# A change to a kernel

A Trainium2 kernel in raw Bass. Each change is traced through the code before it is run; then its result is given, and at the end why.

## The inputs

From the reference program:

~~~python
kernel_name = 'mk_gnn_preln_d1_gnn_r8_615f7c'
~~~

The reference program's inputs, by name, type and shape:

~~~text
x: float32 [1250, 768]
src: int32 [20000]
dst: int32 [20000]
edge_type_34: int32 [20000]
L0_gnn_W_rel: float32 [34, 768, 768]
L0_gnn_W_root: float32 [768, 768]
L0_gnn_b_rgcn: float32 [768]
L0_gnn_W_gcn: float32 [768, 768]
L0_gnn_b_gcn: float32 [768]
~~~

## The kernel

This version passes the check below. Parts that the changes do not touch are left out, as marked.

~~~python
import concourse.bass as bass
from concourse import mybir
from contextlib import ExitStack
def relational_gnn_kernel(
    nc: bass.Bass,
    x: bass.AP,
    src: bass.AP,
    dst: bass.AP,
    edge_type: bass.AP,
    W_rel: bass.AP,
    W_root: bass.AP,
    b_rgcn: bass.AP,
    W_gcn: bass.AP,
    b_gcn: bass.AP,
    out: bass.AP,
):
    f32, f32r, f16, i32 = mybir.dt.float32, mybir.dt.float32r, mybir.dt.float16, mybir.dt.int32
    ALU = mybir.AluOpType
    ACT = mybir.ActivationFunctionType
    AX = mybir.AxisListType
    P = 128
    N, D = x.shape
    E = src.shape[0]
    R = W_rel.shape[0]
    ND, NB = 125, 10
    EP, ET = 125, 160
    assert ND * NB == N and EP * ET == E
    KC = D // P
    HALF = D // 2
    BANK = 512
    G = R + NB
    MSG_TILES = (E + R * P) // P
    U = 6
    AGG_TILES = -(-((E + NB * (P - 1)) // P) // U) * U
    TW = 192
    assert MSG_TILES % 2 == 0 and max(MSG_TILES, AGG_TILES) < TW
    LAYERS = R + 2
    WN = KC * D
    EPS = 1e-5
    EARLY = 2
    COLS = ET // (NB - EARLY)
    assert COLS * (NB - EARLY) == ET
    SURE_PAIRS = ET // 2
    assert 2 * SURE_PAIRS <= MSG_TILES and ET % 2 == 0 and (MSG_TILES - 2 * SURE_PAIRS) % NB == 0
    AGG_GROUPS = AGG_TILES // U
    SURE_GROUPS = -(-E // (U * P))
    LAYER, BLK, TOTAL, END = range(4)
    h_dram = nc.dram_tensor("h_rows", (N, D), f32, kind="Internal").ap()
    msg_dram = nc.dram_tensor("message_rows", (MSG_TILES * P, D), f32, kind="Internal").ap()
    inv_dram = nc.dram_tensor("inverse_counts", (N * R, 1), f32, kind="Internal").ap()
    xw_dram = nc.dram_tensor("xw_rows", (N, D), f32, kind="Internal").ap()
    def nodes(ap):
        return ap.rearrange("(b d) f -> d b f", b=NB)
    def weights(ap):
        return ap.rearrange("(c p) n -> p c n", c=KC)
    with ExitStack() as ctx:
        def sb(name, shape, dt):
            return ctx.enter_context(nc.sbuf_tensor(name, shape, dt))
        def sem(name):
            return ctx.enter_context(nc.semaphore(name))
        ring_at = -(-nc.sbuf_base // 32) * 32
        sb("ring_memory", [P, 5 * WN], f32)
        free_at = [ring_at + 8 * WN]
        def placed(name, shape, dt, size):
            here = free_at[0]
            free_at[0] += -(-size // 32) * 32
            assert free_at[0] <= ring_at + 16 * WN
            return nc.alloc_sbuf_tensor_at(name, shape, dt, offset=here)
        wr = nc.alloc_sbuf_tensor_at("w_ring", [P, 2, 2, KC, D], f32r, offset=ring_at)
        wraw = nc.alloc_sbuf_tensor_at("w_raw", [P, KC, D], f32, offset=ring_at + 16 * WN)
        rows6 = wraw
        xt = sb("x_nodes", [ND, NB, D], f32)
        acc = sb("acc", [ND, NB, D], f32)
# ... lines 74 to 76 left out
        ysb = [sb(f"y_out{u}", [P, D], f32) for u in range(2)]
        idx_src = sb("idx_src", [P, TW], i32)
        idx_cell = sb("idx_cell", [P, TW], i32)
        idx_msg = sb("idx_msg", [P, TW], i32)
# ... lines 81 to 90 left out
        part_f = sb("part_f", [P, 1], f32)
        idxbuf = [sb(f"idxbuf{u}", [P, 1], i32) for u in range(U)]
        cellbuf = [sb(f"cellbuf{u}", [P, 1], i32) for u in range(2)]
        invbuf = [sb(f"invbuf{u}", [P, 1], f32) for u in range(2)]
        selector = [sb(f"selector{u}", [P, P], f32) for u in range(3)]
        psT = [ctx.enter_context(nc.psum_tensor(f"psT{u}", [P, 2 * BANK], f32)) for u in range(2)]
        psY = [ctx.enter_context(nc.psum_tensor(f"psY{u}", [P, 2 * BANK], f32)) for u in range(2)]
        def tview(u, m):
            return psT[u][:, 0:D].rearrange("p (c m) -> p c m", c=KC)[:, :, 0:m]
        def product_view(bank, m):
            return bank[0:m, :].rearrange("p (h n) -> p h n", h=2)[:, :, 0:HALF]
        def yview(u, m):
            return product_view(psY[u], m)
        def agg_psum(n):
            bank = (psY[0], psY[1], psT[0])[n]
            return bank[0:ND, :].rearrange("p (h n) -> p h n", h=2)[:, :, 0:HALF]
        def halves(ap):
            return ap.rearrange("p (h n) -> p h n", h=2)
# ... lines 109 to 122 left out
        s_tables2 = sem("dst_tables_ready")
        s_inv, s_invst = sem("inverse_ready"), sem("inverse_stored")
        s_deg, s_sdeg = sem("degree_ready"), sem("sqrt_degree_ready")
        s_tables = sem("tables_ready")
        s_rowi, s_celli = sem("row_index_copied"), sem("cell_index_copied")
        s_xb, s_rb = sem("x_plus_bias"), sem("root_plus_bias")
        s_rows = [sem(f"rows_gathered{u}") for u in range(2)]
        s_invg = [sem(f"inverse_gathered{u}") for u in range(2)]
        s_T, s_hi, s_lo = sem("tile_transposed"), sem("tile_hi"), sem("tile_lo")
        s_prod, s_evac = sem("tile_product"), sem("tile_evacuated")
        s_yst = [sem(f"messages_stored{u}") for u in range(2)]
        s_g6 = [[sem(f"agg{ph}_gathered{u}") for u in range(U)] for ph in range(2)]
        s_ai = [sem(f"agg{ph}_index") for ph in range(2)]
        s_sel = [sem(f"agg{ph}_selector") for ph in range(2)]
        s_ap = [sem(f"agg{ph}_product") for ph in range(2)]
        s_aa = [sem(f"agg{ph}_added") for ph in range(2)]
        s_passed = sem("waits_passed")
        s_xw, s_xwst = sem("xw_ready"), sem("xw_stored")
        s_fin, s_out = sem("out_ready"), sem("out_stored")
        s_self = sem("start_sums_ready")
        prep = ctx.enter_context(ExitStack())
        def tmp(name, shape, dt):
            return prep.enter_context(nc.sbuf_tensor(name, shape, dt))
        edges_i = placed("edges_i", [EP, 3, ET], i32, 12 * ET)
        src_f, dst_f, rel_f, blk_f, dp1_f, cell_f = (
            placed(name, [EP, ET], f32, 4 * ET) for name in ("src_f", "dst_f", "rel_f", "blk_f", "dp1_f", "cell_f"))
        scan_at = free_at[0]
        scan = placed("group_scan", [EP, G * ET], mybir.dt.int16, 2 * G * ET)
        hot = placed("group_onehot", [EP, G, ET], mybir.dt.int16, 2 * G * ET)
        pos_at = free_at[0]
        pos_f = placed("pos_f", [EP, 2, ET], f32, 8 * ET)
        pos_i = placed("pos_i", [EP, 2, ET], i32, 8 * ET)
        DEEP = COLS // 2
        distance = rows[1][0:EP, :].bitcast(f16)[:, 0:DEEP * P].rearrange("p (k n) -> p k n", k=DEEP)
# ... lines 157 to 183 left out
        oh_c = [placed(f"oh_c{u}", [EP, NB * R], f16, 2 * NB * R) for u in range(DEEP)]
        assert free_at[0] <= pos_at
        oh_lo2 = [tmp(f"oh_lo2{u}", [EP, P], f16) for u in range(2)]
        oh_m2 = [tmp(f"oh_m2{u}", [EP, 3, AGG_TILES], f16) for u in range(2)]
        word = tmp("table_words", [P, 5, TW], i32)
        cnt = tmp("cell_counts", [ND, NB, R], f32)
        inv = tmp("inverse", [ND, NB, R], f32)
        deg = tmp("degree", [ND, 3, NB], f32)
        block = ctx.enter_context(nc.Block())
        def static_view(t):
            return t[:, :, :].rearrange("p c n -> p (c n)")
        def first_pair(j):
            return isinstance(j, int) and j == 0
        def every_pair(eng, pair, between=None):
            pair(0)
            with eng.Fori(1, SURE_PAIRS) as j:
                pair(j)
            if between:
                between()
            total = tiles_done(eng)
            with eng.Fori(SURE_PAIRS, MSG_TILES // 2) as j:
                with eng.If(2 * j < total):
                    pair(j)
        def layer_of(eng, t):
            word = eng.value_load(ctrl[0:1, LAYER, bass.ds(t, 1)], min_val=0, max_val=4 * R - 1)
            return word // 4, (word // 2) % 2, word % 2
        def tiles_done(eng):
            return eng.value_load(ctrl[0:1, TOTAL, 0:1], min_val=2 * SURE_PAIRS, max_val=MSG_TILES)
        def later_groups(eng, group):
            with eng.Fori(1, SURE_GROUPS) as j:
                group(j)
            total = dst_tiles_done(eng)
            with eng.Fori(SURE_GROUPS, AGG_GROUPS) as j:
                with eng.If(U * j < total):
                    group(j)
        def dst_tiles_done(eng):
            return eng.value_load(ctrl[0:1, TOTAL, 1:2], min_val=U * SURE_GROUPS, max_val=AGG_TILES)
        def tiles_to_end(eng, b):
            if b == NB - 1:
                return dst_tiles_done(eng)
            return eng.value_load(ctrl[0:1, END, b:b + 1], min_val=1, max_val=AGG_TILES)
        @block.sync
        def _(sp):
            for n, a in enumerate((src, dst, edge_type)):
                sp.dma_start(edges_i[:, n, :], a.rearrange("(p t) -> p t", p=EP)).then_inc(s_edges, 16)
            sp.dma_start(xt[:, :, :], nodes(x)).then_inc(s_x, 16)
            sp.dma_start(wraw[:, :, :], weights(W_root)).then_inc(s_wload, 16)
            sp.dma_start(brow, b_rgcn.partition_broadcast(ND)).then_inc(s_bias, 16)
            sp.dma_start(bgcn, b_gcn.partition_broadcast(ND)).then_inc(s_bias, 16)
            def load_relation(r):
                sp.wait_ge(s_wlo, 2 * r + 2)
                sp.wait_ge(s_whi, 2 * r + 2)
                sp.dma_start(wraw[:, :, :],
                             W_rel[bass.ds(r, 1), :, :].rearrange("o (c p) n -> p (o c) n", c=KC)
                             ).then_inc(s_wload, 16)
            load_relation(0)
            sp.wait_ge(s_zero, 1)
            part = (MSG_TILES - 2 * SURE_PAIRS) // NB * P
            spare = part * D // (P * P)
            for b in range(NB):
                sp.wait_ge(s_hst, 16 * (b + 1))
                at = 2 * SURE_PAIRS * P + b * part
                sp.dma_start(msg_dram[at:at + part, :].rearrange("r (k d) -> (r k) d", d=P)
                             .rearrange("(n p) d -> p n d", p=P),
                             selector[0][:, :].unsqueeze(1).broadcast_to((P, spare, P))).then_inc(s_fill, 16)
            with sp.Fori(1, R) as r:
                load_relation(r)
            sp.wait_ge(s_wlo, 2 * R + 2)
            sp.wait_ge(s_whi, 2 * R + 2)
            sp.dma_start(wraw[:, :, :], weights(W_gcn)).then_inc(s_wload, 16)
            for b in range(NB):
                sp.wait_ge(s_xw, b + 1)
                sp.dma_start(xw_dram[b * ND:(b + 1) * ND, :], acc[:, b, :]).then_inc(s_xwst, 16)
            for b in range(NB):
                sp.wait_ge(s_fin, b + 1)
                sp.dma_start(out[b * ND:(b + 1) * ND, :], acc[:, b, :]).then_inc(s_out, 16)
            sp.wait_ge(s_out, 16 * NB)
        @block.gpsimd
        def _(pool):
            nc.gpsimd.iota(iota_i[:, :], [[1, R * NB]], base=0, channel_multiplier=0).then_inc(s_iota, 1)
            nc.gpsimd.iota(part_i[:, :], [[0, 1]], base=0, channel_multiplier=1).then_inc(s_iota, 1)
            nc.gpsimd.memset(selector[0][:, :], 0.0).then_inc(s_zero, 1)
            for n in range(2):
                cs = slice(n * KC // 2, (n + 1) * KC // 2)
                pool.wait_ge(s_whi, n + 1)
                nc.gpsimd.tensor_tensor(wr[:, 0, 1, cs, :], wraw[:, cs, :], wr[:, 0, 0, cs, :].bitcast(f32),
                                        ALU.subtract).then_inc(s_wlo, 1)
            pool.wait_ge(s_bias, 32)
            for b in range(NB):
                pool.wait_ge(s_h, b + 1)
                nc.gpsimd.tensor_tensor(xt[:, b, :], xt[:, b, :], bgcn, ALU.add).then_inc(s_xb, 1)
                pool.wait_ge(s_dev, b + 1)
                nc.gpsimd.tensor_tensor(acc[:, b, :], acc[:, b, :], brow, ALU.add).then_inc(s_rb, 1)
            pool.wait_ge(s_tables, 1)
            pool.wait_ge(s_hst, 16 * NB)
            def gather_h(t, u):
                nc.gpsimd.tensor_copy(idxbuf[u][:, :], idx_src[:, bass.ds(t, 1)]).then_inc(s_rowi, 1)
                pool.wait_ge(s_rowi, t + 1)
                pool.sem_inc(s_passed)
                nc.gpsimd.indirect_dma_start(
                    rows[u][:, :], None, h_dram,
                    bass.IndirectOffsetOnAxis(idxbuf[u][:, 0:1], 0)).then_inc(s_rows[u], 16)
            def gather_inverse(t, u):
                nc.gpsimd.tensor_copy(cellbuf[u][:, :], idx_cell[:, bass.ds(t, 1)]).then_inc(s_celli, 1)
                pool.wait_ge(s_celli, t + 1)
                pool.sem_inc(s_passed)
                nc.gpsimd.indirect_dma_start(
                    invbuf[u][:, :], None, inv_dram,
                    bass.IndirectOffsetOnAxis(cellbuf[u][:, 0:1], 0)).then_inc(s_invg[u], 16)
            def pair(j):
                for u in range(2):
                    pool.wait_ge(s_T, 2 * j + (u + 1))
                    gather_h(2 * j + (u + 2), u)
                    if not first_pair(j):
                        pool.wait_ge(s_evac, 2 * j + (u - 1))
                        pool.sem_inc(s_passed)
                    gather_inverse(2 * j + u, u)
            for u in range(2):
                gather_h(u, u)
            pool.wait_ge(s_invst, 16)
            pool.wait_ge(s_fill, 16 * NB)
            every_pair(pool, pair)
            def gather_rows(ph, w, u, index, table):
                nc.gpsimd.tensor_copy(idxbuf[u][:, :], index[:, bass.ds(w, 1)]).then_inc(s_ai[ph], 1)
                pool.wait_ge(s_ai[ph], w + 1)
                pool.sem_inc(s_passed)
                nc.gpsimd.indirect_dma_start(
                    rows6[:, u, :], None, table,
                    bass.IndirectOffsetOnAxis(idxbuf[u][:, 0:1], 0)).then_inc(s_g6[ph][u], 16)
            for ph, index, table in ((0, idx_msg, msg_dram), (1, idx_xw, xw_dram)):
                if ph == 0:
                    pool.wait_ge(s_tables2, 1)
                    for u in range(2):
                        pool.wait_ge(s_yst[u], tiles_done(pool) * 8)
                        pool.sem_inc(s_passed)
                    pool.wait_ge(s_whi, 2 * LAYERS)
                    pool.wait_ge(s_wlo, 2 * LAYERS)
                else:
                    pool.wait_ge(s_xwst, 16 * NB)
                for u in range(U):
                    gather_rows(ph, u, u, index, table)
                def group(j):
                    for u in range(U):
                        pool.wait_ge(s_ap[ph], U * j + (u - U + 1))
                        gather_rows(ph, U * j + u, u, index, table)
                later_groups(pool, group)
        @block.scalar
        def _(act):
            def split_hi(dest):
                for n in range(2):
                    cs = slice(n * KC // 2, (n + 1) * KC // 2)
                    nc.scalar.copy(dest(cs), wraw[:, cs, :]).then_inc(s_whi, 1)
            def distances(g):
                if not (isinstance(g, int) and g == 0):
                    act.wait_ge(s_hotd, g)
                for k in range(DEEP):
                    last = nc.scalar.activation(distance[:, k, :], iota_h[0:EP, 1:P + 1], ACT.Abs,
                                                bias=dp1_f[:, bass.ds(g * DEEP + k, 1)], scale=-1.0)
                last.then_inc(s_dist, 1)
            def in_block_onehots(g, half):
                act.wait_ge(s_dist, g + 1)
                nc.scalar.activation(oh_d[:, half, :, :], distance[:, :, :], ACT.Relu,
                                     bias=ones[0:EP, 0:1], scale=-1.0).then_inc(s_hotd, 1)
            act.wait_ge(s_dp1, 1)
            distances(0)
            act.wait_ge(s_wload, 16)
            split_hi(lambda cs: wr[:, 0, 0, cs, :])
            act.wait_ge(s_stats, 1)
            nc.scalar.activation(nrm[:, 0, :], nrm[:, 1, :], ACT.Sqrt).then_inc(s_std, 1)
            act.wait_ge(s_norm, 1)
            act.wait_ge(s_x, 16)
            def dense_hi(b, u):
                act.wait_ge(s_dT, b + 1)
                nc.scalar.copy(ahi[u][:, :, 0:ND], tview(0, ND)).then_inc(s_dhi, 1)
            def block_h(b):
                if not first_pair(b):
                    act.wait_ge(s_dT, b)
                    act.wait_ge(s_hst, 16 * b)
                nc.scalar.activation(rows[0][0:ND, :].unsqueeze(1), xt[:, bass.ds(b, 1), :], ACT.Relu,
                                     bias=nrm[:, 2, bass.ds(b, 1)],
                                     scale=nrm[:, 1, bass.ds(b, 1)]).then_inc(s_h, 1)
                act.wait_ge(s_h, b + 1)
                act.dma_start(h_dram[bass.ds(b * ND, ND), :], rows[0][0:ND, :]).then_inc(s_hst, 16)
            def root_out(b, bank):
                act.wait_ge(s_dprod, b + 1)
                nc.scalar.activation(acc[:, bass.ds(b, 1), :].rearrange("p o (h n) -> p (o h) n", h=2),
                                     product_view(bank, ND), ACT.Copy).then_inc(s_dev, 1)
            for b in range(EARLY):
                block_h(b)
# ... lines 373 to 375 left out
            def second_half(b):
                k = b - EARLY
                dense_hi(b, 0)
                if not (isinstance(k, int) and k == 0):
                    act.wait_ge(s_tab, k * COLS)
                distances(2 * k + 1)
                in_block_onehots(2 * k + 1, 1)
            def first_half(b):
                k = b - EARLY
                block_h(b)
                act.wait_ge(s_tab, k * COLS - DEEP)
                distances(2 * k)
                in_block_onehots(2 * k, 0)
                root_out(b - 1, psY[0])
# ... lines 390 to 401 left out
            def tile_hi(t, u):
                act.wait_ge(s_T, t + 1)
                nc.scalar.copy(ahi[u][:, :, :], tview(0, P)).then_inc(s_hi, 1)
            def split_next_hi(t, very_first):
                rel, slot, first = layer_of(act, t)
                with act.If(first == 1):
                    if not very_first:
                        act.wait_ge(s_prod, t)
                    act.wait_ge(s_wload, rel * 16 + 48)
                    split_hi(lambda cs: wr[:, bass.ds(1 - slot, 1), 0, cs, :].rearrange("p o c n -> p (o c) n"))
            def tile_out(t, u, j):
                act.wait_ge(s_prod, t + 1)
                act.wait_ge(s_invg[u], 16 * j + 16)
                if not first_pair(j):
                    act.wait_ge(s_yst[u], 16 * j)
                nc.scalar.activation(halves(ysb[u][:, :]), yview(u, P), ACT.Copy,
                                     scale=invbuf[u][:, 0:1]).then_inc(s_evac, 1)
                act.wait_ge(s_evac, t + 1)
                act.dma_start(msg_dram[bass.ds(t * P, P), :], ysb[u][:, :]).then_inc(s_yst[u], 16)
            def pair(j):
                for u in range(2):
                    if not (first_pair(j) and u == 0):
                        act.wait_ge(s_prod, 2 * j + u)
                    tile_hi(2 * j + (u + 1), 1 - u)
                    split_next_hi(2 * j + u, first_pair(j) and u == 0)
                    tile_out(2 * j + u, u, j)
            tile_hi(0, 0)
# ... lines 429 to 434 left out
            def gcn_out(b):
                act.wait_ge(s_dprod, NB + b + 1)
                nc.scalar.activation(halves(acc[:, b, :]), yview(b % 2, ND), ACT.Copy,
                                     scale=dinv[:, b:b + 1]).then_inc(s_xw, 1)
# ... lines 439 to 447 left out
            for b in range(NB):
                act.wait_ge(s_aa[1], tiles_to_end(act, b))
                act.sem_inc(s_passed)
                nc.scalar.mul(acc[:, b, :], xt[:, b, :], dinv[:, b:b + 1]).then_inc(s_fin, 1)
        @block.vector
        def _(dve):
            chain = [0]
            V = nc.vector
            def step(ins):
                chain[0] += 1
                ins.then_inc(s_dve, 1)
                dve.wait_ge(s_dve, chain[0])
            def inverse_sqrt(y, v, root, t):
                step(V.reciprocal(root, root))
                step(V.tensor_tensor(t, root, root, ALU.mult))
                step(V.scalar_tensor_tensor(t, t, -0.5, v, ALU.mult, ALU.mult))
                step(V.tensor_scalar(t, t, 1.5, None, ALU.add))
                step(V.tensor_tensor(y, root, t, ALU.mult))
            dve.wait_ge(s_iota, 2)
            V.tensor_copy(part_f[:, :], part_i[:, :])
            V.tensor_copy(iota_h[:, :], iota_i[:, :])
            V.memset(ones[:, :], 1.0)
            V.memset(c128[:, :], float(P))
            step(V.tensor_copy(iota_f[:, :], iota_i[:, 0:TW]))
            V.tensor_scalar(tri[:, :], iota_f[:, 0:P], part_f[:, 0:1], None, ALU.is_gt)
            V.tensor_scalar(mcol[:, 0:1], part_f[:, :], 1.0, None, ALU.is_ge)
            V.tensor_scalar(mcol[:, 1:2], part_f[:, :], float(R), None, ALU.is_lt)
            V.tensor_scalar(mcol[:, 2:3], part_f[:, :], float(R + 1), None, ALU.is_ge)
            V.tensor_scalar(mcol[:, 5:6], part_f[:, :], float(R), None, ALU.is_ge)
            step(V.tensor_scalar(ident[:, :], iota_f[:, 0:P], part_f[:, 0:1], None, ALU.is_equal))
            V.tensor_scalar(masks[:, 0, :], ones[0:G, :], mcol[0:G, 0:1], mcol[0:G, 1:2], ALU.mult, ALU.mult)
            V.tensor_scalar(masks[:, 1, :], ones[0:G, :], mcol[0:G, 1:2], None, ALU.mult)
            V.tensor_scalar(masks[:, 2, :], ones[0:G, :], mcol[0:G, 2:3], None, ALU.mult)
            step(V.tensor_scalar(upto[:, :], tri[0:G, R + 1:R + 1 + NB], mcol[0:G, 5:6], None, ALU.mult))
            def split_lo(dest, layer2):
                for n in range(2):
                    cs = slice(n * KC // 2, (n + 1) * KC // 2)
                    dve.wait_ge(s_whi, layer2 + (n + 1))
                    if not isinstance(layer2, int):
                        dve.sem_inc(s_passed)
                    V.tensor_tensor(dest(1, cs), wraw[:, cs, :], dest(0, cs).bitcast(f32),
                                    ALU.subtract).then_inc(s_wlo, 1)
            def edges_to_float():
                dve.wait_ge(s_edges, 48)
                V.tensor_copy(src_f[:, :], edges_i[:, 0, :])
                V.tensor_copy(dst_f[:, :], edges_i[:, 1, :])
                step(V.tensor_copy(rel_f[:, :], edges_i[:, 2, :]))
            def node_block():
                step(V.tensor_scalar(blk_f[:, :], dst_f[:, :], float(ND), None, ALU.is_ge))
                for k in range(2, NB):
                    step(V.scalar_tensor_tensor(blk_f[:, :], dst_f[:, :], float(k * ND), blk_f[:, :],
                                                ALU.is_ge, ALU.add))
                step(V.scalar_tensor_tensor(dp1_f[:, :], blk_f[:, :], -float(ND), dst_f[:, :],
                                            ALU.mult, ALU.add))
                V.scalar_tensor_tensor(cell_f[:, :], blk_f[:, :], float(R), rel_f[:, :], ALU.mult, ALU.add)
                step(V.tensor_scalar(dp1_f[:, :], dp1_f[:, :], 1.0, None, ALU.add))
                step(V.tensor_copy(edge_v[:, 2, :], src_f[:, :]))
                V.scalar_tensor_tensor(src_f[:, :], src_f[:, :], 2048.0, dst_f[:, :],
                                       ALU.mult, ALU.add).then_inc(s_dp1, 1)
            def dense_lo(b):
                dve.wait_ge(s_dhi, b + 1)
                u = b if isinstance(b, int) and b < EARLY else 0
                V.tensor_tensor(alo[u][:, :, 0:ND], tview(0, ND), ahi[u][:, :, 0:ND].bitcast(f32),
                                ALU.subtract).then_inc(s_dlo, 1)
            def relation_onehot():
                step(V.tensor_tensor(hot[:, 0:R, :], rel_f[:, :].unsqueeze(1).broadcast_to((EP, R, ET)),
                                     iota_f[0:EP, 0:R].unsqueeze(2).broadcast_to((EP, R, ET)), ALU.is_equal))
            def block_onehot():
                step(V.tensor_tensor(hot[:, R:G, :], blk_f[:, :].unsqueeze(1).broadcast_to((EP, NB, ET)),
                                     iota_f[0:EP, 0:NB].unsqueeze(2).broadcast_to((EP, NB, ET)), ALU.is_equal))
            def totals():
                part, width = hot, ET
                part3 = scan[:, :].rearrange("p (g t) -> p g t", g=G)
                while width % 2 == 0 and width > ET // 8:
                    width //= 2
                    step(V.tensor_tensor(part3[:, :, 0:width], part[:, :, 0:width],
                                         part[:, :, width:2 * width], ALU.add))
                    part = part3
                step(V.tensor_reduce(tot[:, :], part3[:, :, 0:width], AX.X, ALU.add))
                step(V.tensor_tensor_scan(tots[:, :], tot[:, :], tot[:, :], 0.0, ALU.add, ALU.max))
            edges_to_float()
            node_block()
            relation_onehot()
            block_onehot()
            totals()
            V.tensor_copy(tri_t[:, :], tri[0:G, 0:G]).then_inc(s_sm_in, 1)
            dve.wait_ge(s_x, 16)
            for b in range(NB):
                V.bn_stats(stats[:, 0, :], xt[:, b, 0:HALF])
                step(V.bn_stats(stats[:, 1, :], xt[:, b, HALF:D]))
                step(V.bn_aggr(mv[:, b, :], stats[:, :, :].rearrange("p a b -> p (a b)")))
            V.tensor_scalar(nrm[:, 1, :], mv[:, :, 1], EPS, None, ALU.add).then_inc(s_stats, 1)
            dve.wait_ge(s_std, 1)
            inverse_sqrt(nrm[:, 1, :], nrm[:, 1, :], nrm[:, 0, :], nrm[:, 2, :])
            V.scalar_tensor_tensor(nrm[:, 2, :], mv[:, :, 0], -1.0, nrm[:, 1, :],
                                   ALU.mult, ALU.mult).then_inc(s_norm, 1)
            dve.wait_ge(s_sm, 1)
            step(V.tensor_scalar(ncol[:, 0:1], psY[0][0:G, 0:1], float(P - 1), None, ALU.add))
            step(V.tensor_copy(ncol_i[:, 0:1], ncol[:, 0:1]))
            step(V.tensor_scalar(ncol_i[:, 1:2], ncol_i[:, 0:1], 7, None, ALU.arith_shift_right))
            step(V.tensor_copy(ncol[:, 1:2], ncol_i[:, 1:2]))
            step(V.tensor_scalar(ncol[:, 2:3], ncol[:, 1:2], mcol[0:G, 1:2], None, ALU.max))
            step(V.tensor_scalar(tri_t[:, 0:R], tri_t[:, 0:R], ncol[:, 2:3], None, ALU.mult))
            step(V.tensor_scalar(tri_t[:, R:G], tri_t[:, R:G], ncol[:, 2:3], masks[:, 2, 0:1],
                                 ALU.mult, ALU.mult))
            step(V.tensor_scalar(mcol[0:G, 3:4], part_f[0:G, :], float(R), None, ALU.is_equal))
            step(V.tensor_scalar(mcol[0:G, 4:5], ncol[:, 2:3], mcol[0:G, 3:4], None, ALU.mult))
            V.scalar_tensor_tensor(tri_t[:, R:G], tri[0:G, R:G], mcol[0:G, 4:5], tri_t[:, R:G],
                                   ALU.mult, ALU.add).then_inc(s_sm_in, 1)
            dve.wait_ge(s_sm, 2)
            step(V.tensor_tensor(delta[:, :], psY[1][0:EP, 8:8 + G], tots[:, :], ALU.subtract))
# ... lines 559 to 566 left out
            step(V.tensor_copy(hot[:, :, 0], savec[:, :]))
            step(V.tensor_tensor(scan[:, :], scan[:, :], hot2, ALU.mult))
            dense_lo(1)
            scan3 = scan[:, :].rearrange("p (g t) -> p g t", g=G)
            def sum_groups(at, n, out):
                odd = []
                while n > 1:
                    if n % 2:
                        odd.append(at + n - 1)
                    n //= 2
                    step(V.tensor_tensor(scan3[:, at:at + n, :], scan3[:, at:at + n, :],
                                         scan3[:, at + n:at + 2 * n, :], ALU.add))
                assert len(odd) == 1
                step(V.tensor_tensor(out, scan3[:, at, :], scan3[:, odd[0], :], ALU.add))
            sum_groups(0, R, pos_f[:, 0, :])
            sum_groups(R, NB, pos_f[:, 1, :])
            step(V.tensor_scalar(pos_i[:, :, :], pos_f[:, :, :], -1.0, None, ALU.add))
            step(V.tensor_scalar(lo_i, pos_i[:, :, :], P - 1, None, ALU.bitwise_and))
            step(V.tensor_scalar(pos_i[:, :, :], pos_i[:, :, :], 7, None, ALU.arith_shift_right))
            V.tensor_copy(lo_f[:, :, :], lo_i).then_inc(s_pos, 1)
            step(V.tensor_copy(hi_f[:, :, :], pos_i[:, :, :]))
            step(V.tensor_scalar(pos_i[:, 1, :], lo_i[:, 0, :], 15, None, ALU.bitwise_and))
            step(V.tensor_copy(pos_f[:, 1, :], pos_i[:, 1, :]))
            step(V.scalar_tensor_tensor(edge_v[:, 1, :], pos_f[:, 1, :], float(P), dp1_f[:, :],
                                        ALU.mult, ALU.add))
            step(V.tensor_tensor(pos_f[:, 0, :], lo_f[:, 0, :], pos_f[:, 1, :], ALU.subtract))
            step(V.tensor_scalar(pos_f[:, 0, :], pos_f[:, 0, :], 1.0 / 16, None, ALU.mult))
            step(V.scalar_tensor_tensor(edge_v[:, 0, :], hi_f[:, 0, :], 8.0, pos_f[:, 0, :],
                                        ALU.mult, ALU.add))
            dve.wait_ge(s_sm, 3)
            step(V.tensor_copy(ncol[:, 3:4], psY[1][0:G, BANK:BANK + 1]))
            V.tensor_scalar(cmpt[:, 0, :], iota_f[0:G, :], ncol[:, 3:4], None, ALU.is_ge)
            V.tensor_scalar(cmpt[:, 1, :], iota_f[0:G, :], ncol[:, 3:4], None,
                            ALU.is_equal).then_inc(s_sm_in, 1)
            def onehots(c, u):
                def col(a):
                    return a[:, bass.ds(c, 1)]
                V.tensor_scalar(oh_lo1[u][:, :], iota_f[0:EP, 0:P], col(lo_f[:, 0, :]), None, ALU.is_equal)
                V.tensor_scalar(oh_m1[u][:, :], iota_f[0:EP, 0:MSG_TILES], col(hi_f[:, 0, :]),
                                col(src_f[:, :]), ALU.is_equal, ALU.mult)
                V.tensor_scalar(oh_c[u][:, :], iota_h[0:EP, :], col(cell_f[:, :]), None,
                                ALU.is_equal).then_inc(s_hot, 1)
            AHEAD = 3
# ... lines 610 to 613 left out
            step(V.tensor_copy(rel_t[:, :], psY[0][:, 64:64 + TW]))
            step(V.tensor_scalar(word[0:1, 0, :], rel_t[0:1, :], 1.0, None, ALU.add))
            step(V.tensor_scalar(word[0:1, 1, :], word[0:1, 0, :], 1, 1, ALU.bitwise_and, ALU.logical_shift_left))
            step(V.tensor_tensor(word[0:1, 2, :], psY[0][0:1, BANK:BANK + TW], word[0:1, 1, :], ALU.add))
            V.scalar_tensor_tensor(ctrl[0:1, LAYER, :], rel_t[0:1, :], 4.0, word[0:1, 2, :],
                                   ALU.mult, ALU.add)
            step(V.tensor_scalar(ctrl[0:1, TOTAL, 0:1], psY[1][0:1, BANK + TW:BANK + TW + 1], 1.0,
                                 float(2 * SURE_PAIRS), ALU.add, ALU.max))
            step(V.tensor_scalar(ctrl[0:1, TOTAL, 0:1], ctrl[0:1, TOTAL, 0:1], 1, 1,
                                 ALU.arith_shift_right, ALU.logical_shift_left))
            V.tensor_scalar(ctrl[0:1, END, 0:NB], psY[1][0:1, BANK + TW + 2:BANK + TW + 2 + NB], 1.0, None,
                            ALU.max)
            V.tensor_scalar(tots[0:1, 0:AGG_GROUPS], iota_f[0:1, 0:AGG_GROUPS], float(U), None, ALU.mult)
            step(V.tensor_copy(savec[0:1, 0:1], psY[1][0:1, BANK + TW + 1:BANK + TW + 2]))
            step(V.tensor_scalar(tots[0:1, 0:AGG_GROUPS], tots[0:1, 0:AGG_GROUPS], savec[0:1, 0:1], None,
                                 ALU.is_lt))
            step(V.tensor_reduce(savec[0:1, 1:2], tots[0:1, 0:AGG_GROUPS], AX.X, ALU.add))
            V.tensor_scalar(ctrl[0:1, TOTAL, 1:2], savec[0:1, 1:2], float(U), float(U * SURE_GROUPS),
                            ALU.mult, ALU.max).then_inc(s_ctrl, 1)
            def dst_onehots(c, u):
                def col(a):
                    return a[:, bass.ds(c, 1)]
                V.tensor_scalar(oh_lo2[u][:, :], iota_h[0:EP, 0:P], col(lo_f[:, 1, :]), None, ALU.is_equal)
                for n in range(3):
                    last = V.tensor_scalar(oh_m2[u][:, n, :], iota_h[0:EP, 0:AGG_TILES], col(hi_f[:, 1, :]),
                                           col(edge_v[:, n, :]), ALU.is_equal, ALU.mult)
                last.then_inc(s_hot2, 1)
            def root_block(b, peeled):
                for i in range(COLS):
                    c = (b - EARLY) * COLS + i
                    if not (peeled and i < DEEP):
                        dve.wait_ge(s_tab, (b - EARLY) * COLS + (i - DEEP + 1))
                    if not (peeled and i < AHEAD):
                        onehots(c, i % DEEP)
                    if i == 7:
                        dense_lo(b)
            root_block(EARLY, True)
            with dve.Fori(EARLY + 1, NB) as b:
                root_block(b, False)
            for a in (idx_src, idx_cell, idx_msg, idx_xw):
                V.memset(a[:, :], 0)
            step(V.memset(dloc[:, :], -1.0))
            dve.wait_ge(s_tab, ET)
            M = MSG_TILES
            step(V.tensor_copy(word[:, 0, 0:M], psT[1][:, 0:M]))
            step(V.tensor_scalar(word[:, 1, 0:M], word[:, 0, 0:M], 2047, None, ALU.bitwise_and))
            V.tensor_scalar(idx_src[:, 0:M], word[:, 0, 0:M], 11, None, ALU.arith_shift_right)
            V.scalar_tensor_tensor(idx_cell[:, 0:M], word[:, 1, 0:M], float(R), rel_t[:, 0:M],
                                   ALU.mult, ALU.add).then_inc(s_tables, 1)
            split_lo(lambda part, cs: wr[:, 1, part, cs, :], 2)
            def tile_lo(t, u):
                dve.wait_ge(s_hi, t + 1)
                V.tensor_tensor(alo[u][:, :, :], tview(0, P), ahi[u][:, :, :].bitcast(f32),
                                ALU.subtract).then_inc(s_lo, 1)
            def split_next_lo(t):
                rel, slot, first = layer_of(dve, t)
                with dve.If(first == 1):
                    split_lo(lambda part, cs: wr[:, bass.ds(1 - slot, 1), part, cs, :]
                             .rearrange("p o c n -> p (o c) n"), 2 * rel + 4)
            columns = [True]
            def pair(j):
                for u in range(2):
                    tile_lo(2 * j + (u + 1), 1 - u)
                    if columns[0]:
                        if not first_pair(j):
                            dve.wait_ge(s_tab2, 2 * j + (u - 1))
                        dst_onehots(2 * j + u, u)
                    split_next_lo(2 * j + u)
            def unpack():
                columns[0] = False
                A = AGG_TILES
                dve.wait_ge(s_tab2, ET)
                V.tensor_copy(idx_xw[:, 0:A], psT[1][:, 2 * A:3 * A])
                V.tensor_copy(word[:, 0, 0:A], psT[1][:, 0:A])
                step(V.tensor_copy(word[:, 1, 0:A], psT[1][:, A:2 * A]))
                step(V.tensor_scalar(word[:, 2, 0:A], word[:, 1, 0:A], 7, None, ALU.arith_shift_right))
                V.scalar_tensor_tensor(idx_msg[:, 0:A], word[:, 0, 0:A], 16.0, word[:, 2, 0:A],
                                       ALU.mult, ALU.add)
                step(V.tensor_scalar(word[:, 3, 0:A], word[:, 1, 0:A], P - 1, None, ALU.bitwise_and))
                V.tensor_scalar(dloc[:, 0:A], word[:, 3, 0:A], -1.0, None, ALU.add).then_inc(s_tables2, 1)
                dve.wait_ge(s_sdeg, 1)
                V.tensor_copy(degree[:, :], deg[:, 0, :])
                inverse_sqrt(dinv[:, :], deg[:, 0, :], deg[:, 1, :], deg[:, 2, :])
            tile_lo(0, 0)
            step(V.tensor_copy(cnt[:, :, :], psT[1][0:ND, BANK:BANK + NB * R].rearrange("p (b r) -> p b r", b=NB)))
            V.tensor_reduce(deg[:, 0, :], cnt[:, :, :], AX.X, ALU.add)
            step(V.tensor_scalar(inv[:, :, :], cnt[:, :, :], 1.0, None, ALU.max))
            V.tensor_scalar(deg[:, 0, :], deg[:, 0, :], 1.0, None, ALU.add).then_inc(s_deg, 1)
            V.reciprocal(inv[:, :, :], inv[:, :, :]).then_inc(s_inv, 1)
            every_pair(dve, pair, unpack)
            def aggregate(ph, into):
                def select(w, u):
                    V.tensor_scalar(selector[u][:, :], iota_f[:, 0:P], dloc[:, bass.ds(w, 1)], None,
                                    ALU.is_equal).then_inc(s_sel[ph], 1)
                def add(w, u):
                    blk = dve.value_load(ctrl[0:1, BLK, bass.ds(w, 1)], min_val=0, max_val=NB - 1)
                    dve.wait_ge(s_ap[ph], w + 1)
                    if not (isinstance(w, int) and w == 0):
                        dve.wait_ge(s_aa[ph], w)
                    sums = into[:, bass.ds(blk, 1), :].rearrange("p o (h n) -> p (o h) n", h=2)
                    V.tensor_tensor(sums, agg_psum(u), sums, ALU.add).then_inc(s_aa[ph], 1)
                select(0, 0)
                select(1, 1)
# ... lines 717 to 719 left out
                def group(j):
                    for u in range(U):
                        select(U * j + (u + 2), (u + 2) % 3)
                        add(U * j + u, u % 3)
                later_groups(dve, group)
            dve.wait_ge(s_fill, 16 * NB)
            aggregate(0, acc)
            step(V.tensor_tensor(deg[:, 1, :], degree[:, :], dinv[:, :], ALU.mult))
            def sums_start(b):
                dve.wait_ge(s_xw, b + 1)
                V.scalar_tensor_tensor(xt[:, b, :], xt[:, b, :], deg[:, 1, b:b + 1], acc[:, b, :],
                                       ALU.mult, ALU.add).then_inc(s_self, 1)
            dve.wait_ge(s_xb, NB)
            for b in range(NB):
# ... lines 734 to 743 left out
        def _(pe):
            mm = nc.tensor.matmul
            def transpose_block(source, u):
                for c in range(KC):
                    last = nc.tensor.transpose(tview(u, ND)[:, c, :], source[:, c * P:(c + 1) * P],
                                               ident[0:ND, 0:ND])
                last.then_inc(s_dT, 1)
            def product(a, m, w_hi, w_lo, bank, hs=(0, 1)):
                for h in hs:
                    o = bank[0:m, h * BANK:h * BANK + HALF]
                    for c in range(KC):
                        hi, lo = ahi[a][:, c, 0:m], alo[a][:, c, 0:m]
                        mm(o, hi, w_hi(c, h), start=(c == 0), stop=False)
                        mm(o, hi, w_lo(c, h), start=False, stop=False)
                        last = mm(o, lo, w_hi(c, h), start=False, stop=(c == KC - 1))
                return last
            def static_w(slot, part):
                return lambda c, h: wr[:, slot, part, c, h * HALF:(h + 1) * HALF]
# ... lines 762 to 773 left out
            for b in range(EARLY):
                pe.wait_ge(s_dlo, b + 1)
                if b == 0:
                    pe.wait_ge(s_wlo, 2)
                else:
                    pe.wait_ge(s_dev, b)
                product(b, ND, static_w(0, 0), static_w(0, 1), psT[1]).then_inc(s_dprod, 1)
# ... lines 781 to 790 left out
            def move(k, i, start):
                pe.wait_ge(s_hot, k * COLS + (i + 1))
                u = i % DEEP
                if u == 0:
                    pe.wait_ge(s_hotd, 2 * k + (i // DEEP + 1))
                mm(psT[1][:, 0:MSG_TILES], oh_lo1[u][:, :], oh_m1[u][:, :], start=start, stop=False,
                   skip_group_check=True)
                mm(psT[1][:, BANK:BANK + NB * R], oh_d[:, i // DEEP, u, :], oh_c[u][:, :], start=start,
                   stop=False, skip_group_check=True).then_inc(s_tab, 1)
            def root_block(b, peeled):
# ... lines 801 to 803 left out
                for i in range(COLS):
                    move(b - EARLY, i, peeled and i == 0)
                    if i == 6:
                        if peeled:
# ... lines 808 to 817 left out
            def dst_move(c, u, start, stop):
                pe.wait_ge(s_hot2, c + 1)
                mm(psT[1][:, 0:3 * AGG_TILES], oh_lo2[u][:, :],
                   oh_m2[u][:, :, :].rearrange("p v t -> p (v t)"), start=start, stop=stop,
                   skip_group_check=True).then_inc(s_tab2, 1)
            def tile_transpose(t, u, count):
                pe.wait_ge(s_rows[u], 16 * count)
                for c in range(KC):
                    last = nc.tensor.transpose(tview(0, P)[:, c, :], rows[u][:, c * P:(c + 1) * P], ident[:, :])
                last.then_inc(s_T, 1)
            def tile_product(t, u):
                rel, slot, _ = layer_of(pe, t)
                pe.wait_ge(s_wlo, 2 * rel + 4)
                part = [wr[:, bass.ds(slot, 1), k, :, :].rearrange("p o c n -> p (o c) n") for k in range(2)]
                product(u, P, lambda c, h: part[0][:, c, h * HALF:(h + 1) * HALF],
                        lambda c, h: part[1][:, c, h * HALF:(h + 1) * HALF], psY[u]).then_inc(s_prod, 1)
            columns = [True]
            def pair(j):
                for u in range(2):
                    pe.wait_ge(s_lo, 2 * j + (u + 1))
                    tile_transpose(2 * j + (u + 1), 1 - u, j + (1 + u))
                    if not first_pair(j):
                        pe.wait_ge(s_evac, 2 * j + (u - 1))
                    tile_product(2 * j + u, u)
                    if columns[0]:
                        dst_move(2 * j + u, u, first_pair(j) and u == 0, False)
            def columns_done():
                columns[0] = False
            pe.wait_ge(s_tables, 1)
            tile_transpose(0, 0, 1)
            every_pair(pe, pair, columns_done)
            pe.wait_ge(s_evac, tiles_done(pe))
            def aggregate(ph):
                def sums(w, u, count):
                    pe.wait_ge(s_sel[ph], w + 1)
                    pe.wait_ge(s_g6[ph][u], 16 * count)
                    for h in range(2):
                        last = mm(agg_psum(u % 3)[:, h, :], selector[u % 3][:, 0:ND],
                                  rows6[:, u, :][:, h * HALF:(h + 1) * HALF], start=True, stop=True)
                    last.then_inc(s_ap[ph], 1)
                for u in range(U):
                    if u >= 3:
                        pe.wait_ge(s_aa[ph], u - 2)
                    sums(u, u, 1)
                def group(j):
                    for u in range(U):
                        pe.wait_ge(s_aa[ph], U * j + (u - 2))
                        sums(U * j + u, u, j + 1)
                later_groups(pe, group)
# ... lines 867 to 869 left out
            transpose_block(acc[:, 0, :], 1)
            pe.wait_ge(s_aa[0], dst_tiles_done(pe))
            for b in range(NB):
                pe.wait_ge(s_dlo, NB + b + 1)
# ... lines 874 to 880 left out
_INS = ['x', 'src', 'dst', 'edge_type_34', 'L0_gnn_W_rel', 'L0_gnn_W_root', 'L0_gnn_b_rgcn', 'L0_gnn_W_gcn',
        'L0_gnn_b_gcn']
_OUTS = [((1250, 768), 'float32')]
def kernel(**inputs):
# ... lines 885 to 890 left out
    for name in _INS:
        a = _np.ascontiguousarray(inputs[name])
        arrays[f"in_{name}_dram"] = a
        args.append(nc.dram_tensor(f"in_{name}_dram", a.shape, _mybir.dt.from_np(a.dtype), kind="ExternalInput").ap())
    for i, (shape, dtype) in enumerate(_OUTS):
        dt = _mybir.dt.from_np(_np.dtype(dtype))
        args.append(nc.dram_tensor(f"out_{i}_dram", shape, dt, kind="ExternalOutput").ap())
# ... lines 898 to 902 left out
~~~

## The check

Each version is built for the chip and then run in the instruction-level simulator with its race detector on. The run must end, and the outputs must be finite and agree with the reference within bounds. A version can fail by a data race, a semaphore race, a deadlock, NaN or inf, wrong values, a read of memory that it has not written, or a refusal by the build. The simulator fills memory that was never written with NaN and refuses most reads of bytes that still belong to an earlier tile.

## Change 1, to the kernel above

~~~diff
--- before.py
+++ after.py
@@ -25,6 +25,8 @@
     ND, NB = 125, 10
     EP, ET = 125, 160
     assert ND * NB == N and EP * ET == E
+    RECIPROCAL = (1 << 20) // ND + 1
+    assert N * RECIPROCAL < 1 << 24 and all(n * RECIPROCAL >> 20 == n // ND for n in range(N))
     KC = D // P
     HALF = D // 2
     BANK = 512
@@ -303,16 +305,20 @@
             pool.wait_ge(s_invst, 16)
             pool.wait_ge(s_fill, 16 * NB)
             every_pair(pool, pair)
-            def gather_rows(ph, w, u, index, table):
-                nc.gpsimd.tensor_copy(idxbuf[u][:, :], index[:, bass.ds(w, 1)]).then_inc(s_ai[ph], 1)
-                pool.wait_ge(s_ai[ph], w + 1)
-                pool.sem_inc(s_passed)
-                nc.gpsimd.indirect_dma_start(
-                    rows6[:, u, :], None, table,
-                    bass.IndirectOffsetOnAxis(idxbuf[u][:, 0:1], 0)).then_inc(s_g6[ph][u], 16)
             for ph, index, table in ((0, idx_msg, msg_dram), (1, idx_xw, xw_dram)):
+                def copy_index(w, u):
+                    nc.gpsimd.tensor_copy(idxbuf[u][:, :], index[:, bass.ds(w, 1)]).then_inc(s_ai[ph], 1)
+                def gather_rows(w, u):
+                    pool.wait_ge(s_ai[ph], w + 1)
+                    pool.sem_inc(s_passed)
+                    nc.gpsimd.indirect_dma_start(
+                        rows6[:, u, :], None, table,
+                        bass.IndirectOffsetOnAxis(idxbuf[u][:, 0:1], 0)).then_inc(s_g6[ph][u], 16)
                 if ph == 0:
                     pool.wait_ge(s_tables2, 1)
+                copy_index(0, 0)
+                copy_index(1, 1)
+                if ph == 0:
                     for u in range(2):
                         pool.wait_ge(s_yst[u], tiles_done(pool) * 8)
                         pool.sem_inc(s_passed)
@@ -321,11 +327,21 @@
                 else:
                     pool.wait_ge(s_xwst, 16 * NB)
                 for u in range(U):
-                    gather_rows(ph, u, u, index, table)
+                    gather_rows(u, u)
+                    if u + 2 < U:
+                        copy_index(u + 2, u + 2)
+                def copy_ahead(j, u):
+                    ahead = (u + 2) % U
+                    pool.wait_ge(s_g6[ph][ahead], 16 * (j + (u + 2) // U))
+                    pool.sem_inc(s_passed)
+                    copy_index(U * j + (u + 2), ahead)
+                copy_ahead(0, U - 2)
+                copy_ahead(0, U - 1)
                 def group(j):
                     for u in range(U):
                         pool.wait_ge(s_ap[ph], U * j + (u - U + 1))
-                        gather_rows(ph, U * j + u, u, index, table)
+                        gather_rows(U * j + u, u)
+                        copy_ahead(j, u)
                 later_groups(pool, group)
         @block.scalar
         def _(act):
@@ -493,10 +509,9 @@
                 V.tensor_copy(dst_f[:, :], edges_i[:, 1, :])
                 step(V.tensor_copy(rel_f[:, :], edges_i[:, 2, :]))
             def node_block():
-                step(V.tensor_scalar(blk_f[:, :], dst_f[:, :], float(ND), None, ALU.is_ge))
-                for k in range(2, NB):
-                    step(V.scalar_tensor_tensor(blk_f[:, :], dst_f[:, :], float(k * ND), blk_f[:, :],
-                                                ALU.is_ge, ALU.add))
+                step(V.tensor_scalar(pos_i[:, 0, :], dst_f[:, :], float(RECIPROCAL), None, ALU.mult))
+                step(V.tensor_scalar(pos_i[:, 0, :], pos_i[:, 0, :], 20, None, ALU.arith_shift_right))
+                step(V.tensor_copy(blk_f[:, :], pos_i[:, 0, :]))
                 step(V.scalar_tensor_tensor(dp1_f[:, :], blk_f[:, :], -float(ND), dst_f[:, :],
                                             ALU.mult, ALU.add))
                 V.scalar_tensor_tensor(cell_f[:, :], blk_f[:, :], float(R), rel_f[:, :], ALU.mult, ALU.add)
@@ -656,10 +671,10 @@
             dve.wait_ge(s_tab, ET)
             M = MSG_TILES
             step(V.tensor_copy(word[:, 0, 0:M], psT[1][:, 0:M]))
+            V.tensor_scalar(idx_src[:, 0:M], word[:, 0, 0:M], 11, None, ALU.arith_shift_right).then_inc(s_tables, 1)
             step(V.tensor_scalar(word[:, 1, 0:M], word[:, 0, 0:M], 2047, None, ALU.bitwise_and))
-            V.tensor_scalar(idx_src[:, 0:M], word[:, 0, 0:M], 11, None, ALU.arith_shift_right)
             V.scalar_tensor_tensor(idx_cell[:, 0:M], word[:, 1, 0:M], float(R), rel_t[:, 0:M],
-                                   ALU.mult, ALU.add).then_inc(s_tables, 1)
+                                   ALU.mult, ALU.add)
             split_lo(lambda part, cs: wr[:, 1, part, cs, :], 2)
             def tile_lo(t, u):
                 dve.wait_ge(s_hi, t + 1)
~~~

### Trace

1. The hunks, in order.
- Hunk 1 adds `RECIPROCAL` and a Python assert.
- Hunk 2 splits `gather_rows` into `copy_index` (writes `idxbuf[u]`, increments `s_ai[ph]`) and `gather_rows` (indirect DMA into `rows6`). It issues `copy_index(0, 0)` and `copy_index(1, 1)` before the `s_yst` and `s_xwst` waits.
- Hunk 3 adds `copy_ahead`, which waits on `s_g6[ph][ahead]` and copies index column `U*j + u + 2`.
- Hunk 4 computes `blk_f` by a multiply and a shift through `pos_i[:, 0, :]`.
- Hunk 5 moves `then_inc(s_tables, 1)` from the `idx_cell` write to the `idx_src` write, which now stands earlier.

2. Hunk 1. N = 1250, ND = 125. 1048576 // 125 = 8388, so RECIPROCAL = 8389. 1250 × 8389 = 10,486,250, below 2^24 = 16,777,216. The excess is 8389 × 125 − 1048576 = 49, so the error of n × 8389 / 2^20 over n/125 is at most 1249 × 49 / (125 × 2^20), about 0.0005, below 1/125. At n = 124 the product is 1,040,236 and shifts to 0; at n = 125 it is 1,048,625 and shifts to 1; at n = 1249 it is 10,477,861 and shifts to 9. The assert holds.

3. Hunk 4. The product is an integer below 2^24, which the fp32 datapath holds exactly, so the int32 output is exact. `pos_i` has its own bytes from `placed`, after `pos_f`; all three instructions are `step`s, so write precedes read. Does another buffer share those bytes? `oh_c` and its neighbours end at `free_at[0] <= pos_at`, below `pos_f`. The region lies under `ring_at + 16 * WN`, so it misses `wraw`, and lies in slot 1 of `wr`, which `split_lo(... wr[:, 1, ...], 2)` writes on VectorE much later. The removed loop held only `step` waits on `s_dve`, whose count `chain` follows. The values of `blk_f` are unchanged.

4. Hunk 5, readers released by `s_tables`. TensorE's `pe.wait_ge(s_tables, 1)` precedes `tile_transpose(0, 0, 1)`, which writes `psT[0]`. The read of `psT[1][:, 0:M]` is a `step` before the increment in both versions, so the later `dst_move` into `psT[1]` still follows it. On GpSimd, `pool.wait_ge(s_tables, 1)` now covers `idx_src` only, which is enough for `gather_h`.

5. Hunk 5, `idx_cell`. VectorE writes `idx_cell[:, 0:M]` with no increment, two instructions after the signal. GpSimd reads it in `gather_inverse(0, 0)`: `tensor_copy(cellbuf[u], idx_cell[:, ds(t, 1)])`. Does any wait order the two? Before that read stand `pool.wait_ge(s_invst, 16)`, `s_fill`, and `pool.wait_ge(s_T, 1)`. `s_inv` is incremented by `V.reciprocal(inv, inv).then_inc(s_inv, 1)`, and between the `idx_cell` write and that line are `split_lo`, `tile_lo(0, 0)` and two `step`s, each a later VectorE instruction whose completion VectorE waits for. The Trainium skill, page "PSUM — Partial Sum Buffer", states that the VectorE queue is strict FIFO and that an increment attached to an instruction fires at its completion. The store of `inv` that increments `s_invst` is in left-out lines (429 to 434 follow `tile_hi(0, 0)`), so the link from `s_inv` to `s_invst` is not printed. The printed lines neither show a fault here nor fully close the question.

6. Hunks 2 and 3, counts. The copies go in column order: 0, 1, then 2 to 5 inside the first loop, then `copy_ahead(0, 4)` gives column 6 into buffer 0 and `copy_ahead(0, 5)` column 7 into buffer 1. So `s_ai` reaches w + 1 at column w, matching `gather_rows`. For `copy_ahead(0, 4)`: ahead = 0, value 16 × (0 + 1) = 16, the gather of tile 0, which was the reader of `idxbuf[0]`. In group 1, u = 0 copies column 8 into buffer 2 after `s_g6[2] >= 16` (tile 2); u = 4 copies column 12 into buffer 0 after `s_g6[0] >= 32` (tile 6, issued at u = 0). In group 10, u = 3 copies column 65 into buffer 5 after 160, tile 59, the tenth gather on that buffer. Each awaited DMA is issued earlier on the same queue, so no cycle forms, and the next gather on that semaphore is issued only after the wait.

7. Bounds. E = 20000, AGG_TILES = ceil(((20000 + 1270) // 128 = 166) / 6) × 6 = 168, AGG_GROUPS = 28, SURE_GROUPS = 27. The last group j = 27 copies up to column 162 + 7 = 169, below TW = 192; those columns hold the zeros of `V.memset(a[:, :], 0)`. No unwritten column is read.

8. Phase 1 start. The two surplus copies of phase 0 go into buffers 0 and 1 after `s_g6[0][0]` and `s_g6[0][1]` reach their final counts, so phase 1's `copy_index(0, 0)` and `(1, 1)` meet no gather in flight. They do rewrite bytes that the surplus copies wrote, with no wait on the last two `s_ai[0]` increments. Both are GpSimd copies over the same partitions, each core writing its own sixteen in queue order; this is a lesser suspicion. Buffers 2 to 5 are copied after `s_xwst`, as before.

9. Phase 0 start. `idxbuf[0]` and `idxbuf[1]` are also the index buffers of `gather_h`, whose `indirect_dma_start(rows[u], None, h_dram, IndirectOffsetOnAxis(idxbuf[u][:, 0:1], 0))` signals only `s_rows[u]`. Let T be `tiles_done`, even and at least 160; take T = 160, last j = 79. GpSimd runs: `wait_ge(s_T, 159)`, `gather_h(160, 0)`, `wait_ge(s_evac, 157)`, `gather_inverse(158, 0)`, `wait_ge(s_T, 160)`, `gather_h(161, 1)`, `wait_ge(s_evac, 158)`, `gather_inverse(159, 1)`. Then come `wait_ge(s_tables2, 1)`, `copy_index(0, 0)` and `copy_index(1, 1)`.

10. Does any of those waits cover gather 160, which reads `idxbuf[0]`? `s_T = 160` is the transpose of tile 159, which waited on `s_rows[1]` for gather 159. `s_evac = 158` concerns tile 157. `s_tables2` is raised in `unpack` after `s_tab2 >= 160`; that count comes from `dst_move(159, 1)`, which TensorE issues after `tile_transpose(160, 0, 81)` and its wait `s_rows[0] >= 16 × 81`. For T = 160 this chain closes buffer 0. For larger T, `unpack` precedes the extra pairs, so `s_tables2` says nothing about gather T, and `copy_index(0, 0)` is unordered with it. Before the change the wait `s_yst[1] >= 8T` stood first and covered gather T through tile T − 1's product, which follows transpose T.

11. Buffer 1. Gather T + 1 signals `s_rows[1]` to 16 × (T/2 + 1). TensorE's highest wait on `s_rows[1]` is count j + 1 = T/2. No printed line waits for that count on `s_rows[1]` itself. How the race detector dates a DMA's index read, the Trainium skill does not say. Its page "DMA: Bandwidth & Descriptors" states that Q7 cores build the descriptors of GpSimd DMAs, which places the index read near issue. The old loop does not settle this: it rewrote `idxbuf[u]` without GpSimd waits on `s_rows`, but there `s_T` covered it transitively.

12. Resolving step 11. In the passing code `gather_rows(0, 1, 1, ...)` wrote `idxbuf[1]` after `s_yst`, `s_whi`, `s_wlo` and `s_ai`; none descends from a wait on `s_rows[1]` at its last count. That version passes, so either the conflict is not counted or those waits cover it in another way. Now the copies follow gathers T and T + 1 by one inverse gather, with the reading DMAs plausibly still in flight. With eight relations each padded to whole tiles, 20000/128 = 156.25 plus about four tiles gives roughly 160 to 162.

13. Weighing. Hunks 1 and 4 are exact, the counts and bounds of hunk 3 close, and no deadlock appears. The `idx_cell` read rests on a chain whose last link is unprinted. The first likely fault is the write of `idxbuf[1]`, and of `idxbuf[0]` when T exceeds 160, directly behind `gather_h` DMAs that read them, with the `s_yst` waits now placed after the copies. The pass of the old code on buffer 1 leaves real doubt, but the forecast is a data race on `idxbuf`.

Verdict before the run: it fails with a data race (chance of passing: 40 in 100).

### Result

The version failed with a data race.

~~~text
RaceCondition: Single-core race (core 0)
WRITE(idxbuf0) without proper synchronization with prior op READ(idxbuf0) that updates rows_gathered0 to 1376, but this WRITE only waited on rows_gathered0 >= 1360.
Prior Instruction I-380 :  PL DMACopy out=[dt.float32@h_gathered0_set:[[768, 128], [1, 768]]] in=[dt.float32@h_rows_set:[[768, 1250], [1, 768]], dt.int32@idxbuf0_set:[[1, 128], [1, 1]], R[Pool_last_index_378]] queue=qPoolDynamic mode=Copy oob_is_err=True cce_op=AluOpType.bypass single_packet=False ant_dge_precooked=False  update:S[rows_gathered0]+=16
Current Instruction I-425 :  PL TensorCopy wait:S[dst_tables_ready]>=1 out=[dt.int32@idxbuf0_set:[[1, 128], [1, 1]]] in=[dt.int32@idx_msg_set:[[192, 128], [1, 1]]]  update:S[agg0_index]++1
~~~

## Trying a fix

Step 10 found it: T = 170, so gather 170 raises `rows_gathered0` to 8 × 170 + 16 = 1376, while the transpose of tile 168 proves only 1360. `copy_index(0, 0)` needs 1376, and step 11's `copy_index(1, 1)` needs the same count on `s_rows[1]`, so both are awaited.

~~~diff
--- before.py
+++ after.py
@@ -317,4 +317,7 @@
                 if ph == 0:
                     pool.wait_ge(s_tables2, 1)
+                    for u in range(2):
+                        pool.wait_ge(s_rows[u], tiles_done(pool) * 8 + 16)
+                        pool.sem_inc(s_passed)
                 copy_index(0, 0)
                 copy_index(1, 1)
~~~

Each buffer carries T/2 + 1 gathers, so 8T + 16 is the final count for both, reachable without later work and hence free of deadlock. Both copies then follow their last reader, still ahead of the `s_yst` waits. Phase 1 is covered by the final `s_g6[0]` waits of `copy_ahead`. The remaining risks are a hidden race on `idx_cell`, whose chain through `s_invst` is partly unprinted, and the surplus copies that increment `s_ai`. Chance of passing: 84 in 100.

The patched version failed with a data race.

~~~text
RaceCondition: Single-core race (core 0)
WRITE(idxbuf0) without proper synchronization with prior op WRITE(idxbuf0) which is Pool instruction #1038, but this WRITE is only synchronized with Pool instructions through #1036.
Prior Instruction I-618 :  PL TensorCopy out=[dt.int32@idxbuf0_set:[[1, 128], [1, 1]]] in=[dt.int32@idx_msg_set:R[Pool_tmp_623][[192, 128], [1, 1]]]  update:S[agg0_index]++1
Current Instruction I-716 :  PL TensorCopy out=[dt.int32@idxbuf0_set:[[1, 128], [1, 1]]] in=[dt.int32@idx_xw_set:[[192, 128], [1, 1]]]  update:S[agg1_index]++1
~~~

### A second try, on top of the first

The first race is gone: the run passed phase 0's first copies and shows the fault that step 8 held lesser. The current instruction, I-716, is phase 1's `copy_index(0, 0)`, reading `idx_xw`. The prior one, I-618, is Pool #1038, a surplus copy from `copy_ahead` in phase 0's last group; Pool is synchronized only through #1036. With Q = `dst_tiles_done`, phase 0 copies columns 0 to Q + 1, which raises `s_ai[0]` to Q + 2, but the last gather waits only for Q. The `s_g6[0]` waits before the surplus copies cover older readers, not those copies. The lines `copy_ahead(0, U - 2)` and `copy_ahead(0, U - 1)` set the lead of two. One wait for Q + 2 before phase 1's copies covers both `idxbuf0` and the same slip on `idxbuf1`.

~~~diff
--- before.py
+++ after.py
@@ -320,4 +320,7 @@
                         pool.wait_ge(s_rows[u], tiles_done(pool) * 8 + 16)
                         pool.sem_inc(s_passed)
+                else:
+                    pool.wait_ge(s_ai[0], dst_tiles_done(pool) + 2)
+                    pool.sem_inc(s_passed)
                 copy_index(0, 0)
                 copy_index(1, 1)
~~~

The first loop makes six copies, the two calls before `group` make it eight, and each group after the first adds six, so `s_ai[0]` ends at exactly Q + 2 and the wait can end. It closes both surplus writes. Buffers 2 to 5 already had their copies awaited by their gathers. A later fault in phase 1 could still show, though its loop repeats the waits that phase 0 ran cleanly. Chance of passing: 90 in 100.

The patched version passed the check.

The runs confirm that the two waits together clear both reports; the patched version was not run on a chip. The patch cures the faults, and both early copies still precede the `s_yst` and `s_xwst` waits. The `s_rows[1]` wait was not tested alone. "The first loop makes six copies" is false: two precede the loop, which makes four, so the total Q + 2 stands. The first try's "Phase 1 is covered by the final `s_g6[0]` waits" is true of the gathers' reads alone; those waits do not cover the two surplus writes.

## Why change 1 failed

The first message points to the rule: with no drain between, the checker holds an indirect DMA's index read open until a wait proves that DMA complete, directly or through other semaphores. In the passing kernel the `s_yst[1]` wait stood before the copy. Store 169 follows product 169, which TensorE issues after transposing tile 170 and its `s_rows[0]` wait.

The second run gives another rule: queue order alone does not order two Pool writes of the same bytes for the checker; a wait or an explicit drain must cover the earlier write's completion. Before the change `gather_rows` held copy and wait together, so no copy was left unawaited. The copies two columns ahead ended that pairing, and the last two of phase 0 had no gather to await them.

The Trainium skill, page "GPSIMD Engine Reference", says consecutive Pool instructions are no barrier between Q7 cores, but each core takes its own share in order. These copies cover the same partitions, so harm on a chip from the second fault is unclear, as it is from the index read.

The trace in hindsight. Step 10 decided the first fault: beyond the sure pairs `s_tables2` says nothing about gather T. Step 8 named the second rewrite but called it "a lesser suspicion"; the second run reported it. Step 12 is false in "roughly 160 to 162": T is 170. Its "eight relations" is false too: R = 8 would make `MSG_TILES` 164, and the assert `(MSG_TILES - 2 * SURE_PAIRS) % NB == 0` would fail.

Step 13 ranked `idxbuf[1]` first; the message names `idxbuf0`, and whether buffer 1 would also be reported was not run. The passing kernel's rewrite of `idxbuf[1]` drew no report: it stood behind the `s_yst[1]` wait, whose last store ScalarE issued after its `s_invg[1]` wait for an inverse gather that Pool issued after gather T + 1.

Step 5 is false in "whose completion VectorE waits for" as applied to `split_lo` and `tile_lo(0, 0)`: they increment `s_wlo` and `s_lo`, and VectorE waits for the two `step`s alone. The patched version keeps the `idx_cell` write without an increment, and it drew no report.

To carry over. When an index copy is hoisted above existing waits, find the last indirect DMA that reads that index buffer, including look-ahead gathers and the data-dependent extra trips. Check that a wait still standing before the copy reaches that DMA's final completion count. Where copies run ahead of their gathers, also await the surplus copies at the end before their buffers are written again.
